# Attention section of the raw Bass ViT kernel: filler matmuls between the score, attend and extraction phases, split attend order on the Tensor engine, and a later weight rounding on the Vector engine

A Trainium2 kernel in raw Bass, reviewed for correctness before it was run.

## The reference

~~~python
import numpy as np
import jax
import jax.numpy as jnp
def _softmax(x, axis=-1):
    return jax.nn.softmax(x, axis=axis)
def _gelu(x):
    return jax.nn.gelu(x, approximate=True)
def _silu(x):
    return jax.nn.silu(x)
def _sigmoid(x):
    return jax.nn.sigmoid(x)
def _layernorm(x, axis=-1, eps=1e-05):
    m = jnp.mean(x, axis=axis, keepdims=True)
    v = jnp.var(x, axis=axis, keepdims=True)
    return (x - m) / jnp.sqrt(v + eps)
def _scatter_add(tgt, idx, src, axis=0):
    return tgt.at[idx].add(src)
def _segment_sum(src, seg, n):
    return jax.ops.segment_sum(src, seg, n)
kernel_name = 'mk_vit_tower_postln_d1_tok_img768_r4_ac5911'
def setup_inputs(seed: int=0):
    np.random.seed(seed)
    _w = jnp.asarray
    def _rec_inputs():
        import jax
        import jax.numpy as jnp
        _rk = jax.random.key(seed)
        x = -0.00040386 + 0.999972 * jax.random.normal(jax.random.fold_in(_rk, 1), (32, 64, 64, 3), jnp.float32)
        return x
    x = _rec_inputs()
    def _L0_tok_setup():
        import jax, jax.numpy as jnp
        import numpy as np
        IMG = 64
        PATCH = 16
        C = 3
        D = 192
        NP_ = (IMG // PATCH) ** 2
        B = 64
        def _patchify(x):
            Bn, H, Wd, Cn = x.shape
            hp, wp = (H // PATCH, Wd // PATCH)
            x = x.reshape(Bn, hp, PATCH, wp, PATCH, Cn)
            x = x.transpose(0, 1, 3, 2, 4, 5)
            return x.reshape(Bn, hp * wp, PATCH * PATCH * Cn)
        key = jax.random.key(seed)
        k1, k2, k3 = jax.random.split(key, 3)
        x = jax.random.normal(k1, (B, IMG, IMG, C), dtype=jnp.float32)
        patch_dim = C * PATCH * PATCH
        W = jax.random.normal(k2, (patch_dim, D), dtype=jnp.float32) / np.sqrt(patch_dim)
        b = jnp.zeros((D,), dtype=jnp.float32)
        pos_emb = jax.random.normal(k3, (NP_, D), dtype=jnp.float32) * 0.02
        return {'x': x, 'W': W, 'b': b, 'pos_emb': pos_emb}
    _L0_tok_all = _L0_tok_setup()
    _L0_tok_in = {k: v for k, v in _L0_tok_all.items() if k in ('W', 'b', 'pos_emb')}
    del _L0_tok_all
    def _L0_attn_setup():
        import jax, jax.numpy as jnp
        import numpy as np
        SEQ, BATCH, EMBED = (512, 4, 192)
        NUM_HEADS = 12
        HEAD_DIM = EMBED // NUM_HEADS
        SCALING = HEAD_DIM ** (-0.5)
        key = jax.random.key(seed)
        ks = jax.random.split(key, 9)
        std = 0.02
        d = {'x': jax.random.normal(ks[0], (SEQ, BATCH, EMBED), dtype=jnp.float32)}
        for i, n in enumerate(['q', 'k', 'v', 'out']):
            d[f'W{n}'] = jax.random.normal(ks[1 + 2 * i], (EMBED, EMBED), dtype=jnp.float32) * std
            d[f'b{n}'] = jax.random.normal(ks[2 + 2 * i], (EMBED,), dtype=jnp.float32) * std
        return d
    _L0_attn_all = _L0_attn_setup()
    _L0_attn_in = {k: v for k, v in _L0_attn_all.items() if k in ('Wq', 'bq', 'Wk', 'bk', 'Wv', 'bv', 'Wout', 'bout')}
    del _L0_attn_all
    def _L0_ffn_setup():
        import jax, jax.numpy as jnp
        import numpy as np
        E = 8
        K = 2
        D = 192
        I = 768
        B, S = (2, 512)
        key = jax.random.key(seed)
        ks = jax.random.split(key, 8)
        x = jax.random.normal(ks[0], (B, S, D), dtype=jnp.float32)
        W1 = jax.random.normal(ks[1], (E, D, I), dtype=jnp.float32) * 0.02
        b1 = jnp.zeros((E, I), dtype=jnp.float32)
        W2 = jax.random.normal(ks[2], (E, I, D), dtype=jnp.float32) * 0.02
        b2 = jnp.zeros((E, D), dtype=jnp.float32)
        Wr = jax.random.normal(ks[3], (D, E), dtype=jnp.float32) * 0.02
        br = jnp.zeros((E,), dtype=jnp.float32)
        return {'x': x, 'W1': W1, 'b1': b1, 'W2': W2, 'b2': b2, 'Wr': Wr, 'br': br}
    _L0_ffn_all = _L0_ffn_setup()
    _L0_ffn_in = {k: v for k, v in _L0_ffn_all.items() if k in ('W1', 'b1', 'W2', 'b2', 'Wr', 'br')}
    del _L0_ffn_all
    return {'x': x, 'L0_tok_W': _L0_tok_in['W'], 'L0_tok_b': _L0_tok_in['b'], 'L0_tok_pos_emb': _L0_tok_in['pos_emb'], 'L0_attn_Wq': _L0_attn_in['Wq'], 'L0_attn_bq': _L0_attn_in['bq'], 'L0_attn_Wk': _L0_attn_in['Wk'], 'L0_attn_bk': _L0_attn_in['bk'], 'L0_attn_Wv': _L0_attn_in['Wv'], 'L0_attn_bv': _L0_attn_in['bv'], 'L0_attn_Wout': _L0_attn_in['Wout'], 'L0_attn_bout': _L0_attn_in['bout'], 'L0_ffn_W1': _L0_ffn_in['W1'], 'L0_ffn_b1': _L0_ffn_in['b1'], 'L0_ffn_W2': _L0_ffn_in['W2'], 'L0_ffn_b2': _L0_ffn_in['b2'], 'L0_ffn_Wr': _L0_ffn_in['Wr'], 'L0_ffn_br': _L0_ffn_in['br']}
def reference(x, L0_tok_W, L0_tok_b, L0_tok_pos_emb, L0_attn_Wq, L0_attn_bq, L0_attn_Wk, L0_attn_bk, L0_attn_Wv, L0_attn_bv, L0_attn_Wout, L0_attn_bout, L0_ffn_W1, L0_ffn_b1, L0_ffn_W2, L0_ffn_b2, L0_ffn_Wr, L0_ffn_br):
    import jax
    import jax.numpy as jnp
    def _L0_tok_ref(x, W, b, pos_emb):
        import jax, jax.numpy as jnp
        import numpy as np
        IMG = 64
        PATCH = 16
        C = 3
        D = 192
        NP_ = (IMG // PATCH) ** 2
        B = 64
        def _patchify(x):
            Bn, H, Wd, Cn = x.shape
            hp, wp = (H // PATCH, Wd // PATCH)
            x = x.reshape(Bn, hp, PATCH, wp, PATCH, Cn)
            x = x.transpose(0, 1, 3, 2, 4, 5)
            return x.reshape(Bn, hp * wp, PATCH * PATCH * Cn)
        patches = _patchify(x)
        proj = jnp.einsum('bnd,de->bne', patches, W) + b
        return proj + pos_emb[None, :, :]
    def _L0_attn_ref(x, Wq, bq, Wk, bk, Wv, bv, Wout, bout):
        import jax, jax.numpy as jnp
        import numpy as np
        SEQ, BATCH, EMBED = (512, 4, 192)
        NUM_HEADS = 12
        HEAD_DIM = EMBED // NUM_HEADS
        SCALING = HEAD_DIM ** (-0.5)
        T, B, E = x.shape
        H, Dh = (NUM_HEADS, HEAD_DIM)
        q = (x @ Wq.T + bq) * SCALING
        k = x @ Wk.T + bk
        v = x @ Wv.T + bv
        q = q.reshape(T, B * H, Dh).transpose(1, 0, 2)
        k = k.reshape(T, B * H, Dh).transpose(1, 0, 2)
        v = v.reshape(T, B * H, Dh).transpose(1, 0, 2)
        scores = jnp.einsum('bqd,bkd->bqk', q, k)
        probs = jax.nn.softmax(scores.astype(jnp.float32), axis=-1).astype(scores.dtype)
        attn = jnp.einsum('bqk,bkd->bqd', probs, v)
        attn = attn.transpose(1, 0, 2).reshape(T, B, E)
        return attn @ Wout.T + bout
    def _L0_ffn_ref(x, W1, b1, W2, b2, Wr, br):
        import jax, jax.numpy as jnp
        import numpy as np
        E = 8
        K = 2
        D = 192
        I = 768
        B, S = (2, 512)
        Bv, Sv, Dv = x.shape
        xf = x.reshape(-1, Dv)
        logits = xf @ Wr + br
        gates = jax.nn.softmax(logits, axis=-1)
        top_g, top_i = jax.lax.top_k(gates, K)
        out = jnp.zeros_like(xf)
        for e in range(E):
            w_e = jnp.sum(top_g * (top_i == e), axis=-1)
            h = jax.nn.gelu(xf @ W1[e] + b1[e], approximate=False)
            y = h @ W2[e] + b2[e]
            out = out + w_e[:, None] * y
        return out.reshape(Bv, Sv, Dv)
    h = _L0_tok_ref(x, L0_tok_W, L0_tok_b, L0_tok_pos_emb)
    h = _layernorm(h + _L0_attn_ref(h, L0_attn_Wq, L0_attn_bq, L0_attn_Wk, L0_attn_bk, L0_attn_Wv, L0_attn_bv, L0_attn_Wout, L0_attn_bout), axis=-1)
    h = _layernorm(h + _L0_ffn_ref(h, L0_ffn_W1, L0_ffn_b1, L0_ffn_W2, L0_ffn_b2, L0_ffn_Wr, L0_ffn_br), axis=-1)
    return h
_drawn_inputs = setup_inputs
def setup_inputs(seed=0):
    import zlib
    import numpy as np
    out = dict(_drawn_inputs(seed))
    spreads = {'L0_tok_b': (0.0, 0.1),
     'L0_ffn_b1': (0.0, 0.8),
     'L0_ffn_b2': (0.0, 0.309),
     'L0_ffn_br': (0.0, 0.331)}
    factors = {'L0_tok_pos_emb': 2.764,
     'L0_attn_Wq': 8.0,
     'L0_attn_bq': 8.0,
     'L0_attn_Wk': 8.0,
     'L0_attn_bk': 8.0,
     'L0_attn_Wv': 3.346,
     'L0_attn_bv': 8.0,
     'L0_attn_Wout': 3.262,
     'L0_ffn_W1': 2.774}
    for name, (base, spread) in spreads.items():
        noise = np.random.default_rng([zlib.crc32(name.encode()), seed]).standard_normal(out[name].shape)
        drawn = base * np.exp(spread * noise) if base else spread * noise
        out[name] = jnp.asarray(drawn.astype(out[name].dtype))
    for name, factor in factors.items():
        out[name] = (out[name] * factor).astype(out[name].dtype)
    return out
~~~

## The kernel before

This version passed the check below.

Parts that the change does not touch are left out, as marked.

~~~python
from contextlib import ExitStack
import concourse.bass as bass
from concourse import mybir
F32 = mybir.dt.float32
F32R = mybir.dt.float32r
U32 = mybir.dt.uint32
ALU = mybir.AluOpType
ACT = mybir.ActivationFunctionType
AX = mybir.AxisListType.X
P = 128
PATCH = 16
CHANNELS = 3
HEADS = 12
TOP_K = 2
LN_EPS = 1e-5
BANK = 512
WARM_START, WARM_NORM, WARM_COPY = 10, 8, 3
def build(nc, x, tok_w, tok_b, pos, wq, bq, wk, bk, wv, bv, wout, bout, w1, b1, w2, b2, wr, br, out):
    IMGS, SIDE = x.shape[0], x.shape[1]
    E = tok_w.shape[1]
    NP = SIDE // PATCH
    PATCHES = NP * NP
    TOKENS = IMGS * PATCHES
    PATCH_DIM = PATCH * PATCH * CHANNELS
    RUN = PATCH * CHANNELS
    KC = PATCH_DIM // P
    HD = E // HEADS
    EH = E // 2
    PAIR = 2 * HD
    RT = P // PAIR
    EA, EB = P, E - P
    EXPERTS, HID = w1.shape[0], w1.shape[2]
    HT = HID // P
    HALF = TOKENS // 2
    SCALE = float(HD) ** -0.5
    AS = NP * 2 * IMGS
    BS = AS // 2
    SC = AS + BS
    SLOTS = SC // IMGS
    assert NP * IMGS == P and KC * P == PATCH_DIM and 2 * EB == P and PAIR == IMGS and RT == NP
    assert HEADS * HD == E and EB == 2 * PAIR
    assert EXPERTS == 8 and TOKENS == BANK and NP == 4 and HT == 6
    W1A, W1B = slice(0, HID), slice(HID, 2 * HID)
    with ExitStack() as ctx:
        def sb(name, shape, dt=F32):
            return ctx.enter_context(nc.sbuf_tensor(name, shape, dt))
        def sem(name):
            return ctx.enter_context(nc.semaphore(name))
        low = ctx.enter_context(nc.psum_tensor("banks_0_3", [P, 4, BANK], F32))
        high = ctx.enter_context(nc.psum_tensor("banks_4_7", [P, 4, BANK], F32))
        bank = [(low if i < 4 else high)[:, i % 4, :] for i in range(8)]
        ident = sb("ident", [P, P])
        pos_bc = sb("pos_bc", [P, NP, E])
        tokb_bc = sb("tokb_bc", [P, E])
        pos_bias = sb("pos_bias", [P, NP, E])
        w_nat = [sb(f"{n}_nat", [EH, 2, E]) for n in ("wq", "wk", "wv", "wout")]
        wT = [sb(f"{n}T", [EH, 2, E]) for n in ("wq", "wk", "wv")]
        woutT_a = sb("woutT_a", [EA, E])
        woutT_b = sb("woutT_b", [P, E])
        BROWS = EXPERTS * HT + 4
        QA, QB, KA, KB = range(EXPERTS * HT, BROWS)
        bias_rows = sb("bias_rows", [BROWS, P])
        bias_cols = sb("bias_cols", [P, BROWS])
        bout_bc = sb("bout_bc", [P, E])
        bv_bc = sb("bv_bc", [P, E])
        br_bc = sb("br_bc", [P, EXPERTS])
        b2_sb = sb("b2_sb", [EXPERTS, E])
        wr_a = sb("wr_a", [EA, EXPERTS])
        wr_b = sb("wr_b", [EB, EXPERTS])
        in_block = sb("in_block", [P, RT, 2])
        in_block2 = sb("in_block2", [P, 2, 2])
        is_head = sb("is_head", [P, 2])
        eps = sb("eps", [P, 1])
# ... lines 74 to 76 left out
        hT = sb("hT", [EH, 2, TOKENS])
        row_max = sb("row_max", [P, RT, SLOTS])
        row_sum = sb("row_sum", [P, RT, SLOTS])
        row_inv = sb("row_inv", [P, RT, SLOTS])
        attnT_a = sb("attnT_a", [EA, TOKENS])
        attnT_b = sb("attnT_b", [P, TOKENS])
        y1 = sb("y1", [P, NP, E])
# ... lines 84 to 116 left out
        def stage(scope):
            return lambda name, shape: scope.enter_context(nc.sbuf_tensor(name, shape, F32))
# ... lines 119 to 124 left out
        with ExitStack() as attention:
            of = stage(attention)
            q_a = of("q_a", [P, TOKENS])
            q_b = of("q_b", [P, HALF])
            k_exp_a = of("k_exp_a", [P, PATCHES, 2, IMGS])
            k_exp_b = of("k_exp_b", [P, PATCHES // 2, 2, IMGS])
            shifted = of("shifted", [P, RT, SC])
            expd = of("expd", [P, RT, SC])
            prob = of("prob", [P, RT, SC])
            probT = of("probT", [P, RT, SC])
            attn_first = of("attn_first", [P, TOKENS])
            v_raw = of("v_raw", [P, NP, E])
            v_tok = of("v_tok", [P, NP, E])
        RAW = 3
        h_raw = [sb(f"h_raw{i}", [P, TOKENS]) for i in range(RAW)]
# ... lines 140 to 168 left out
        smax = sem("smax")
        ssub = sem("ssub")
        sexp = sem("sexp")
        ssum = sem("ssum")
        sinv = sem("sinv")
        prob_ready = sem("prob_ready")
        probT_ready = sem("probT_ready")
        attn_done = sem("attn_done")
        attn_step = sem("attn_step")
        attnT_ready = sem("attnT_ready")
# ... lines 179 to 208 left out
        out_ready = sem("out_ready")
        x_src = x.rearrange("b (hp i) w c -> hp b (i w c)", hp=NP)
        x_half = xin.shape[1] // 2
        x_runs = xin[:, :].rearrange("p (s i wp r) -> p s wp i r", s=2, i=PATCH // 2, wp=NP)
        x_pack_runs = x_pack[:, :, :].rearrange("p wp (s i r) -> p s wp i r", s=2, i=PATCH // 2)
        tokw_src = tok_w.rearrange("(c p) e -> p c e", p=P)
        out_dst = out.rearrange("b (hp wp) e -> wp hp b e", hp=NP)
        w2_src = w2.rearrange("e (t p) d -> e p t d", p=P)
        T_X = [0, 1, 2, 5, 6, 7]
        T_WQ, T_WK, T_BIAS, T_H, T_WV, T_WOUT = 3, 4, 8, 9, 11, 12
# ... lines 219 to 221 left out
        def tile_bank(t, par):
            return (t + 2 * par) % 4
        ORDER = [("up", 0), ("up", 1), ("down", 0), ("up", 2), ("down", 1), ("up", 3), ("up", 4),
                 ("down", 2), ("up", 5), ("down", 3)]
        def by_patch(a):
            return a.rearrange("p (wp hp q) -> p hp wp q", wp=NP, hp=NP)
        block = ctx.enter_context(nc.Block())
        @block.sync
        def _(sp):
            for half in range(2):
                cols = slice(x_half * half, x_half * (half + 1))
                sp.dma_start(xin[:, cols], x_src[:, :, cols]) \
                    .then_inc(x_in[half], 16)
                chunks = slice(KC // 2 * half, KC // 2 * (half + 1))
                sp.dma_start(tokw_sb[:, chunks, :], tokw_src[:, chunks, :]).then_inc(tokw_in[half], 16)
            sp.dma_start(bias_rows[0:EXPERTS * HT, :],
                         b1.rearrange("e (t p) -> (e t) p", p=P)).then_inc(bias_in, 16)
            for row, src in ((QA, bq), (KA, bk)):
                src = src.unsqueeze(0)
                sp.dma_start(bias_rows[row:row + 1, :], src[:, 0:EA]).then_inc(bias_in, 16)
                sp.dma_start(bias_rows[row + 1:row + 2, :].rearrange("p (a e) -> p a e", a=2),
                             src[:, EA:E].unsqueeze(1).broadcast_to([1, 2, EB])) \
                    .then_inc(bias_in, 16)
            for n, w in ((2, wv), (3, wout)):
                sp.dma_start(w_nat[n][:, :, :], w.rearrange("(c p) e -> p c e", p=EH)) \
                    .then_inc(w_in[n], 16)
            def load_w1(e, slot):
                sp.dma_start(raw1[slot][:, W1A], w1[e, 0:EA, :]).then_inc(raw1_in[slot], 16)
                for half in range(2):
                    sp.dma_start(raw1[slot][EB * half:EB * (half + 1), W1B], w1[e, EA:E, :]) \
                        .then_inc(raw1_in[slot], 16)
            def load_w2(e, slot):
# ... lines 254 to 270 left out
        def _(pool):
            steps = [0]
            def chain(ins):
                steps[0] += 1
                ins.then_inc(pool_step, 1)
                pool.wait_ge(pool_step, steps[0])
            chain(nc.gpsimd.memset(ident[:, :], 0.0))
            nc.gpsimd.affine_select(out=ident[:, :], in_=ident[:, :], compare_op=ALU.not_equal,
                                    fill=1.0, base=0, pattern=[[-1, P]],
                                    channel_multiplier=1).then_inc(ident_ready, 1)
            for hp in range(NP):
                pool.dma_start(pos_bc[IMGS * hp:IMGS * (hp + 1), :, :].rearrange("p w e -> p (w e)"),
                               pos[NP * hp:NP * (hp + 1), :].rearrange("w e -> (w e)")
                               .partition_broadcast(IMGS)).then_inc(pos_in, 16)
            pool.dma_start(tokb_bc[:, :], tok_b.partition_broadcast(P)).then_inc(pos_in, 16)
            chain(nc.gpsimd.memset(in_block[:, :, :], 1.0))
            chain(nc.gpsimd.affine_select(out=in_block[:, :, :], in_=in_block[:, :, :],
                                          compare_op=ALU.is_ge, fill=0.0, base=0,
                                          pattern=[[-PAIR, RT], [-HD, 2]], channel_multiplier=1))
            chain(nc.gpsimd.affine_select(out=in_block[:, :, :], in_=in_block[:, :, :],
                                          compare_op=ALU.is_ge, fill=0.0, base=HD - 1,
                                          pattern=[[PAIR, RT], [HD, 2]], channel_multiplier=-1))
            chain(nc.gpsimd.tensor_tensor(in_block2[:, :, :], in_block[:, 0:2, :],
                                          in_block[:, 2:4, :], ALU.add))
            chain(nc.gpsimd.tensor_tensor(is_head[:, :], in_block2[:, 0, :], in_block2[:, 1, :],
                                          ALU.add))
            chain(nc.gpsimd.iota(expert_no[:, :], pattern=[[1, EXPERTS]], base=0,
                                 channel_multiplier=0, allow_small_or_imprecise_dtypes=True))
            nc.gpsimd.memset(eps[:, :], LN_EPS).then_inc(masks_ready, 1)
            pool.dma_start(bv_bc[:, :], bv.partition_broadcast(P)).then_inc(small_in, 16)
            pool.dma_start(bout_bc[:, :], bout.partition_broadcast(P)).then_inc(small_in, 16)
            pool.dma_start(br_bc[:, :], br.partition_broadcast(P)).then_inc(small_in, 16)
            pool.dma_start(b2_sb[:, :], b2).then_inc(small_in, 16)
            pool.dma_start(wr_a[:, :], wr[0:EA, :]).then_inc(small_in, 16)
            pool.dma_start(wr_b[:, :], wr[EA:E, :]).then_inc(small_in, 16)
            def split_w1(slot, e):
                pool.wait_ge(w1_hi_ready, e + 1)
# ... lines 308 to 330 left out
            pool.wait_ge(v_raw_ready, NP)
            nc.gpsimd.tensor_tensor(v_tok[:, :, :], v_raw[:, :, :],
                                    bv_bc[:, :].unsqueeze(1).broadcast_to([P, NP, E]),
                                    ALU.add).then_inc(v_ready, 1)
            for r in range(RT):
                pool.wait_ge(sinv, r + 1)
                nc.gpsimd.tensor_tensor(
                    prob[:, r, :].rearrange("p (a k) -> p a k", k=IMGS),
                    expd[:, r, :].rearrange("p (a k) -> p a k", k=IMGS),
                    row_inv[:, r, :].unsqueeze(2).broadcast_to([P, SLOTS, IMGS]),
                    ALU.mult).then_inc(prob_ready, 1)
            split_w1(1, 1)
# ... lines 343 to 349 left out
        def _(act):
# ... lines 351 to 376 left out
            for wp in range(NP):
                act.wait_ge(v_done, wp + 1)
                nc.scalar.copy(v_raw[:, wp, :], bank[4 + wp][:, 0:E]).then_inc(v_raw_ready, 1)
            for r in range(RT):
                act.wait_ge(ssub, r + 1)
                nc.scalar.activation(expd[:, r, :], shifted[:, r, :], ACT.Exp,
                                     scale=SCALE).then_inc(sexp, 1)
            act.wait_ge(attn_done, 1)
            tail = low[0:EB, :, 0:AS].rearrange("p hp (wp h q) -> p hp wp h q", h=2, q=IMGS)
            for h in range(2):
                nc.scalar.activation(by_patch(attnT_b[EB * h:EB * (h + 1), :]), tail[:, :, :, h, :],
# ... lines 388 to 430 left out
        def _(dve):
# ... lines 432 to 435 left out
            dve.wait_ge(ident_ready, 1)
            def hi_w1(slot, landed):
                dve.wait_ge(raw1_in[slot], landed)
                nc.vector.tensor_copy(w1_hi[slot][:, :], raw1[slot][:, :]).then_inc(w1_hi_ready, 1)
# ... lines 440 to 450 left out
            take_item(T_WQ, wT[0][:, :, :].rearrange("p c e -> p (c e)"), bank[3][0:EH, 0:2 * E])
            pack(1)
            take_item(5, xT[:, 3, :], bank[1])
            take_item(7, xT[:, 5, :], bank[3])
            dve.wait_ge(pos_ready, 1)
            for wp in range(NP):
                dve.wait_ge(h_done, wp + 1)
                nc.vector.tensor_tensor(h_tok[:, wp, :], bank[4 + wp][:, 0:E], pos_bias[:, wp, :],
                                        ALU.add).then_inc(h_dve, 1)
            take_item(T_H, hT[:, 0, :], bank[T_H % 4][0:EH, :])
            take_item(T_WV, wT[2][:, :, :].rearrange("p c e -> p (c e)"),
                      bank[T_WV % 4][0:EH, 0:2 * E])
            hi_w1(0, 48)
            dve.wait_ge(masks_ready, 1)
            dve.wait_ge(tp_act, T_BIAS // 2 + 1)
            def expand_k(dst, src, col):
                for h in range(2):
                    ins = nc.vector.tensor_scalar(dst[:, :, h, :],
                                                  src.rearrange("p (a k) -> p a k", k=IMGS),
                                                  bias_cols[:, col:col + 1],
                                                  is_head[:, h:h + 1], ALU.add, ALU.mult)
                ins.then_inc(k_ready, 1)
            dve.wait_ge(qk_done, 2)
            expand_k(k_exp_a, bank[1], KA)
            dve.wait_ge(qk_done, 4)
            expand_k(k_exp_b, bank[3][:, 0:HALF], KB)
            def shift(r):
                scores = bank[r][:, 0:SC].rearrange("p (a k) -> p a k", k=IMGS)
                dve.wait_ge(score_done, r + 1)
                nc.vector.tensor_reduce(row_max[:, r, :], scores, AX, ALU.max).then_inc(smax, 1)
                dve.wait_ge(smax, r + 1)
                nc.vector.tensor_tensor(
                    shifted[:, r, :].rearrange("p (a k) -> p a k", k=IMGS), scores,
                    row_max[:, r, :].unsqueeze(2).broadcast_to([P, SLOTS, IMGS]),
                    ALU.subtract).then_inc(ssub, 1)
            def invert(r):
                dve.wait_ge(sexp, r + 1)
                nc.vector.tensor_reduce(row_sum[:, r, :],
                                        expd[:, r, :].rearrange("p (a k) -> p a k", k=IMGS),
                                        AX, ALU.add).then_inc(ssum, 1)
                dve.wait_ge(ssum, r + 1)
                nc.vector.reciprocal(row_inv[:, r, :], row_sum[:, r, :]).then_inc(sinv, 1)
            def turn(r):
                dve.wait_ge(prob_ready, r + 1)
                nc.vector.transpose(probT[:, r, :], prob[:, r, :]).then_inc(probT_ready, 1)
            shift(0)
            shift(1)
            invert(0)
            shift(2)
            invert(1)
            turn(0)
            shift(3)
            invert(2)
            turn(1)
            invert(3)
            turn(2)
            hi_w1(1, 48)
            turn(3)
            both = high[:, :, 0:AS].rearrange("p hp (wp h q) -> p hp wp h q", h=2, q=IMGS)
            dve.wait_ge(attn_done, 2)
            nc.vector.tensor_scalar(by_patch(attn_first[:, :]), both[:, :, :, 0, :], is_head[:, 0:1],
                                    None, ALU.mult).then_inc(attn_step, 1)
            dve.wait_ge(attn_step, 1)
            for wp in range(NP):
                nc.vector.scalar_tensor_tensor(
                    out=by_patch(attnT_a[:, :])[:, :, wp, :], in0=both[:, :, wp, 1, :],
                    scalar=is_head[:, 1:2], in1=by_patch(attn_first[:, :])[:, :, wp, :],
                    op0=ALU.mult, op1=ALU.add).then_inc(attnT_ready, 1)
            hi_w2(0, 16)
            def add1(wp):
                dve.wait_ge(proj_done, wp + 1)
                nc.vector.tensor_tensor(y1[:, wp, :], bank[wp][:, 0:E], h_bout[:, wp, :],
                                        ALU.add).then_inc(y1_ready, 1)
            def moments(y, y_sem, wp, norm):
                dve.wait_ge(y_sem, wp + 1)
                nc.vector.bn_stats(stats[:, wp, :], y[:, wp, :]).then_inc(stats_ready, 1)
                dve.wait_ge(stats_ready, NP * norm + wp + 1)
                nc.vector.bn_aggr(mv[:, wp, :], stats[:, wp, :]).then_inc(mv_ready, 1)
            def scale(dst, y, wp, norm):
                dve.wait_ge(ln_std, NP * norm + wp + 1)
                nc.vector.reciprocal(rstd[:, wp:wp + 1], std[:, wp:wp + 1]).then_inc(rstd_ready, 1)
                dve.wait_ge(rstd_ready, NP * norm + wp + 1)
                return nc.vector.tensor_scalar(dst[:, wp, :], y[:, wp, :], mv[:, wp, 0:1],
                                               rstd[:, wp:wp + 1], ALU.subtract, ALU.mult)
            dve.wait_ge(hb_ready, 1)
            add1(0)
            add1(1)
            moments(y1, y1_ready, 0, 0)
            moments(y1, y1_ready, 1, 0)
            add1(2)
            scale(x1, y1, 0, 0).then_inc(x1_ready, 1)
            moments(y1, y1_ready, 2, 0)
            add1(3)
            scale(x1, y1, 1, 0).then_inc(x1_ready, 1)
            moments(y1, y1_ready, 3, 0)
            scale(x1, y1, 2, 0).then_inc(x1_ready, 1)
            scale(x1, y1, 3, 0).then_inc(x1_ready, 1)
            dve.wait_ge(x1T_done, 1)
            nc.vector.tensor_copy(xb[:, :], bank[5]).then_inc(x_copied, 1)
            nc.vector.tensor_copy(xb_hi[:, :], bank[5]).then_inc(xb_hi_ready, 1)
            dve.wait_ge(x_copied, 2)
            dve.wait_ge(xa_hi_ready, 1)
            nc.vector.tensor_tensor(xa_lo[:, :], xa[:, :], xa_hi[:, :].bitcast(F32),
                                    ALU.subtract).then_inc(xlo_ready, 1)
            dve.wait_ge(xb_hi_ready, 1)
            nc.vector.tensor_tensor(xb_lo[:, :], xb[:, :], xb_hi[:, :].bitcast(F32),
                                    ALU.subtract).then_inc(xlo_ready, 1)
            rt_count = [1]
            def rt_step(ins, wait=True):
                rt_count[0] += 1
                ins.then_inc(rt, 1)
                if wait:
                    dve.wait_ge(rt, rt_count[0])
            def by_tile(a):
                return a.unsqueeze(2).broadcast_to([P, NP, EXPERTS])
            dve.wait_ge(logit_done, 1)
            rt_step(nc.vector.tensor_tensor(
                logit[:, :, :], bank[6][:, 0:NP * EXPERTS].rearrange("p (a e) -> p a e", a=NP),
                br_bc[:, :].unsqueeze(1).broadcast_to([P, NP, EXPERTS]), ALU.add))
            nc.vector.tensor_reduce(lmax[:, :], logit[:, :, :], AX, ALU.max).then_inc(lmax_ready, 1)
            dve.wait_ge(lmax_ready, 1)
            rt_step(nc.vector.tensor_tensor(lshift[:, :, :], logit[:, :, :], by_tile(lmax[:, :]),
                                            ALU.subtract), wait=False)
            def h_split(t, par, gelus):
                dve.wait_ge(gelu_done, gelus)
                nc.vector.tensor_tensor(h_lo[par][:, t, :], h_raw[t % RAW][:, :],
# ... lines 577 to 598 left out
                    out=chosen[:, wp, :], in0=expert_no[:, :], scalar=top_no[:, wp, 1:2],
                    in1=first[:, wp, :], op0=ALU.is_equal, op1=ALU.add), wait=False)
            dve.wait_ge(rt, rt_count[0])
            rt_step(nc.vector.tensor_tensor(gate_u[:, :, :], lexp[:, :, :], chosen[:, :, :],
                                            ALU.mult))
            nc.vector.tensor_tensor(gate[:, :, :], gate_u[:, :, :], by_tile(linv[:, :]),
                                    ALU.mult).then_inc(gate_ready, 1)
            for t in range(2, 5):
                h_split(t, 0, 2 * (t + 1))
            dve.wait_ge(gateT_done, 1)
            nc.vector.tensor_copy(gateT[:, :], bank[5][0:EXPERTS, :]).then_inc(gateT_ready, 1)
            h_split(5, 0, 12)
            for wp in range(NP):
                dve.wait_ge(s2_done, wp + 1)
                nc.vector.tensor_tensor(acc[:, wp, 0, :], bank[4 + wp][:, 0:E], x1[:, wp, :],
                                        ALU.add).then_inc(acc_ready, 1)
            dve.wait_ge(gate_ready, 1)
            def combine(e, wp):
                dve.wait_ge(s2_done, e * NP + (NP + wp + 1))
                dve.wait_ge(acc_ready, e * NP + (wp + 1))
                nc.vector.scalar_tensor_tensor(
                    out=acc[:, wp, :, :].rearrange("p a e -> p (a e)"), in0=bank[4 + wp][:, 0:2 * E],
                    scalar=gate[:, wp, bass.ds(e, 1)],
                    in1=acc[:, wp, :, :].rearrange("p a e -> p (a e)"),
                    op0=ALU.mult, op1=ALU.add).then_inc(acc_ready, 1)
            def step(e, par, landed1, landed2):
                if landed1 is not None:
                    hi_w1(par, landed1)
                hi_w2(1 - par, landed2)
                for kind, k in ORDER:
                    if kind == "up":
                        h_split(k, 1 - par, (e * HT + (HT + k + 1)) * 2)
                    else:
                        combine(e, k)
            with dve.Fori(0, (EXPERTS - 2) // 2) as i:
                step(i * 2, 0, (i + 2) * 48, (i + 1) * 16)
                step(i * 2 + 1, 1, (i + 2) * 48, (i + 2) * 16)
            step(EXPERTS - 2, 0, None, 16 * (EXPERTS // 2))
            for wp in range(NP):
                combine(EXPERTS - 1, wp)
                dve.wait_ge(acc_ready, EXPERTS * NP + wp + 1)
                nc.vector.tensor_tensor(y2[:, wp, :], acc[:, wp, 0, :], acc[:, wp, 1, :],
                                        ALU.add).then_inc(y2_ready, 1)
                moments(y2, y2_ready, wp, 1)
                scale(y_out, y2, wp, 1).then_inc(out_ready, 1)
        @block.tensor
        def _(pe):
            def item(n, outs_ins):
                wait_item_slot(pe, n)
                for o, i_ in outs_ins:
                    k = i_.shape[0]
                    mm = pe.transpose(o, i_, ident[0:k, 0:k])
                mm.then_inc(tp_full, 1)
            pe.wait_ge(ident_ready, 1)
            def warm(n):
                for _ in range(n):
                    pe.matmul(bank[7][:, 0:P], ident[:, :], ident[:, :], start=True, stop=True)
            warm(WARM_START)
            def turn_w(n, w):
                pe.wait_ge(w_in[w], 16)
                item(n, [(bank[n % 4][0:EH, E * ci + EH * co:E * ci + EH * (co + 1)],
                          w_nat[w][:, co, EH * ci:EH * (ci + 1)]) for ci in range(2) for co in range(2)])
            def turn_x(c):
                item(T_X[c], [(bank[T_X[c] % 4][:, P * wp:P * (wp + 1)],
                               x_pack[:, wp, P * c:P * (c + 1)]) for wp in range(NP)])
            def embed(c):
                n = T_X[c]
                pe.wait_ge(tp_dve if n % 2 else tp_act, n // 2 + 1)
                for wp in range(NP):
                    mm = pe.matmul(bank[4 + wp][:, 0:E], xT[:, c, P * wp:P * (wp + 1)],
                                   tokw_sb[:, c, :], start=(c == 0), stop=(c == KC - 1))
                    if c == KC - 1:
                        mm.then_inc(h_done, 1)
            pe.wait_ge(pack_ready, NP)
            turn_x(0)
            turn_x(1)
            turn_x(2)
            pe.wait_ge(tokw_in[0], 16)
            embed(0)
            embed(1)
            turn_w(T_WQ, 0)
            embed(2)
            turn_w(T_WK, 1)
            pe.wait_ge(pack_ready, 2 * NP)
            turn_x(3)
            turn_x(4)
            turn_x(5)
            pe.wait_ge(tokw_in[1], 16)
            embed(3)
            pe.wait_ge(bias_in, 16 * 5)
            item(T_BIAS, [(bank[T_BIAS % 4][:, 0:BROWS], bias_rows[:, :])])
            embed(4)
            embed(5)
            pe.wait_ge(h_dve, NP)
            for ci in range(2):
                n = T_H + ci
                item(n, [(bank[n % 4][0:EH, P * wp:P * (wp + 1)],
                          h_tok[:, wp, EH * ci:EH * (ci + 1)]) for wp in range(NP)])
            turn_w(T_WV, 2)
            pe.wait_ge(w_in[3], 16)
            wait_item_slot(pe, T_WOUT)
            for half in range(2):
                for co in range(2):
                    pe.matmul(bank[T_WOUT % 4][EB * half:EB * (half + 1),
                                               E + EH * co:E + EH * (co + 1)],
                              w_nat[3][:, co, EA:E], ident[0:EH, 0:EH], start=True, stop=True)
            item(T_WOUT, [(bank[T_WOUT % 4][:, EH * co:EH * (co + 1)], w_nat[3][:, co, 0:EA])
                          for co in range(2)])
            pe.wait_ge(tp_dve, T_H // 2 + 1)
            pe.wait_ge(tp_act, (T_H + 1) // 2 + 1)
            pe.wait_ge(tp_act, T_WOUT // 2 + 1)
            for n, w in ((0, 0), (1, 1)):
                for ci in range(2):
                    mm = pe.matmul(bank[n][:, :], wT[w][:, ci, 0:EA], hT[:, ci, :],
                                   start=(ci == 0), stop=(ci == 1))
                mm.then_inc(qk_done, 1)
            pe.wait_ge(tp_dve, T_WV // 2 + 1)
            for n, w in ((2, 0), (3, 1)):
                for half in range(2):
                    for ci in range(2):
                        mm = pe.matmul(bank[n][EB * half:EB * (half + 1), 0:HALF],
                                       wT[w][:, ci, EA:E], hT[:, ci, HALF * half:HALF * (half + 1)],
                                       start=(ci == 0), stop=(ci == 1))
                mm.then_inc(qk_done, 1)
            for wp in range(NP):
                for ci in range(2):
                    mm = pe.matmul(bank[4 + wp][:, 0:E], hT[:, ci, P * wp:P * (wp + 1)],
                                   wT[2][:, ci, :], start=(ci == 0), stop=(ci == 1))
                mm.then_inc(v_done, 1)
            pe.wait_ge(q_ready, 2)
            pe.wait_ge(k_ready, 2)
            for r in range(RT):
                rows = slice(PAIR * r, PAIR * (r + 1))
                for wp in range(NP):
                    for hp in range(NP):
                        a = wp * NP + hp
                        pe.matmul(bank[r][IMGS * hp:IMGS * (hp + 1), 2 * IMGS * wp:2 * IMGS * (wp + 1)],
                                  q_a[rows, IMGS * a:IMGS * (a + 1)],
                                  k_exp_a[rows, a, :, :].rearrange("p h k -> p (h k)"),
                                  start=True, stop=True)
                for w in range(NP // 2):
                    for hp in range(NP):
                        a = w * NP + hp
                        at = AS + 2 * IMGS * w
                        mm = pe.matmul(bank[r][IMGS * hp:IMGS * (hp + 1), at:at + 2 * IMGS],
                                       q_b[rows, IMGS * a:IMGS * (a + 1)],
                                       k_exp_b[rows, a, :, :].rearrange("p h k -> p (h k)"),
                                       start=True, stop=True)
                mm.then_inc(score_done, 1)
            pe.wait_ge(v_ready, 1)
            pe.wait_ge(ssub, RT)
            def attend(r):
                pe.wait_ge(probT_ready, r + 1)
                out_rows = slice(PAIR * r, PAIR * (r + 1))
                half, pair = divmod(r, 2)
                for w in range(NP // 2):
                    wp = NP // 2 * half + w
                    at = AS + 2 * IMGS * w
                    for hp in range(NP):
                        rows = slice(IMGS * hp, IMGS * (hp + 1))
                        last_b = pe.matmul(bank[hp][PAIR * pair:PAIR * (pair + 1),
                                                    2 * IMGS * wp:2 * IMGS * (wp + 1)],
                                           v_tok[rows, wp, EA + PAIR * pair:EA + PAIR * (pair + 1)],
                                           probT[rows, r, at:at + 2 * IMGS], start=True, stop=True)
                for wp in range(NP):
                    cols = slice(2 * IMGS * wp, 2 * IMGS * (wp + 1))
                    for hp in range(NP):
                        rows = slice(IMGS * hp, IMGS * (hp + 1))
                        last_a = pe.matmul(bank[4 + hp][out_rows, cols],
                                           v_tok[rows, wp, PAIR * r:PAIR * (r + 1)],
                                           probT[rows, r, cols], start=True, stop=True)
                return last_b, last_a
            for r in range(RT):
                last_b, last_a = attend(r)
            last_b.then_inc(attn_done, 1)
            last_a.then_inc(attn_done, 1)
            for wp in range(NP):
                tok = slice(P * wp, P * (wp + 1))
                pe.wait_ge(attnT_ready, wp + 1)
                pe.wait_ge(attnT_b_ready, 2)
                pe.matmul(bank[wp][:, 0:E], attnT_b[:, tok], woutT_b[:, :], start=True, stop=False)
                pe.matmul(bank[wp][:, 0:E], attnT_a[:, tok], woutT_a[:, :], start=False, stop=True) \
                    .then_inc(proj_done, 1)
            warm(WARM_NORM)
            for wp in range(NP):
                cols = slice(P * wp, P * (wp + 1))
                pe.wait_ge(x1_ready, wp + 1)
                for half in range(2):
                    pe.matmul(bank[5][EB * half:EB * (half + 1), cols], x1[:, wp, EA:E],
                              ident[:, :], start=True, stop=True)
                head = pe.transpose(bank[4][:, cols], x1[:, wp, 0:EA], ident[:, :])
            head.then_inc(x1T_done, 1)
            warm(WARM_COPY)
            pe.wait_ge(x_copied, 2)
            for wp in range(NP):
                tok = slice(P * wp, P * (wp + 1))
                dst = bank[6][:, EXPERTS * wp:EXPERTS * (wp + 1)]
                pe.matmul(dst, xa[:, tok], wr_a[:, :], start=True, stop=False)
                mm = pe.matmul(dst, xb[0:EB, tok], wr_b[:, :], start=False, stop=True)
            mm.then_inc(logit_done, 1)
            def up(t, par, first=False):
                b = bank[tile_bank(t, par)][:, :]
                cols = slice(P * t, P * (t + 1))
                tail = slice(HID + P * t, HID + P * (t + 1))
                pe.matmul(b, w1_hi[par][:, cols], xa_hi[:, :], start=True, stop=False)
                pe.matmul(b, w1_lo[par][:, cols], xa_hi[:, :], start=False, stop=False)
                pe.matmul(b, w1_hi[par][:, tail], xb_hi[:, :], start=False, stop=False)
                if first:
                    pe.wait_ge(xlo_ready, 2)
                pe.matmul(b, w1_hi[par][:, cols], xa_lo[:, :], start=False, stop=False)
                pe.matmul(b, w1_hi[par][:, tail], xb_lo[:, :], start=False, stop=True) \
                    .then_inc(s1_done, 1)
            def down(wp, par):
                tok = slice(P * wp, P * (wp + 1))
                def hi(t, start=False, stop=False):
                    return pe.matmul(bank[4 + wp][:, 0:2 * E], h_hi[par][:, t, tok],
                                     w2_s[par][:, t, :, :].rearrange("p a e -> p (a e)"),
                                     start=start, stop=stop, skip_group_check=True)
                hi(0, start=True)
                for t in range(HT):
                    pe.matmul(bank[4 + wp][:, 0:E], h_lo[par][:, t, tok], w2_s[par][:, t, 0, :],
                              start=False, stop=False, skip_group_check=True)
                    if t > 0:
                        mm = hi(t, stop=(t == HT - 1))
                mm.then_inc(s2_done, 1)
            pe.wait_ge(xa_hi_ready, 1)
            pe.wait_ge(xb_hi_ready, 1)
            pe.wait_ge(w1_lo_ready, 2)
            for t in range(HT):
                if t >= 4:
                    pe.wait_ge(gelu_done, 2 * (t - 4 + 1))
                up(t, 0, first=(t == 0))
                if t == 4:
                    pe.wait_ge(gate_ready, 1)
                    for wp in range(NP):
                        mm = pe.matmul(bank[5][0:EXPERTS, P * wp:P * (wp + 1)], gate[:, wp, :],
                                       ident[:, :], start=True, stop=True)
                    mm.then_inc(gateT_done, 1)
            pe.wait_ge(gateT_ready, 1)
            for wp in range(NP):
                pe.matmul(bank[4 + wp][:, 0:E], gateT[:, P * wp:P * (wp + 1)], b2_sb[:, :],
                          start=True, stop=True).then_inc(s2_done, 1)
            def step(e, par):
                for kind, k in ORDER:
# ... lines 843 to 862 left out
_INS = ["x", "L0_tok_W", "L0_tok_b", "L0_tok_pos_emb", "L0_attn_Wq", "L0_attn_bq", "L0_attn_Wk",
        "L0_attn_bk", "L0_attn_Wv", "L0_attn_bv", "L0_attn_Wout", "L0_attn_bout", "L0_ffn_W1",
        "L0_ffn_b1", "L0_ffn_W2", "L0_ffn_b2", "L0_ffn_Wr", "L0_ffn_br"]
def kernel(**inputs):
# ... lines 867 to 871 left out
    for name in _INS:
        a = np.ascontiguousarray(inputs[name])
        arrays[f"in_{name}_dram"] = a
        args.append(nc.dram_tensor(f"in_{name}_dram", a.shape, mybir.dt.from_np(a.dtype),
# ... lines 876 to 878 left out
    out = nc.dram_tensor("out_0_dram", shape, F32, kind="ExternalOutput").ap()
    build(nc, *args, out)
    r = run_bass_kernel_spmd(nc, [arrays], core_ids=[0])
    return r.results[0]["out_0_dram"]
~~~

## The change

The change keeps the PE array clock warm through the softmax and extraction gaps by issuing short identity matmuls into unused columns of bank 7. It splits `attend` into a main part and a tail, so that the main part for the first heads can start before all the scores have been shifted out of banks 0 to 3. On the Vector engine, `hi_w1(1, 48)` moves behind the attention extraction so that it no longer delays `turn(3)`. The arithmetic of the kernel is meant to stay the same.

~~~diff
--- before.py
+++ after.py
@@ -13,9 +13,14 @@
 HEADS = 12
 TOP_K = 2
 LN_EPS = 1e-5
 BANK = 512
-WARM_START, WARM_NORM, WARM_COPY = 10, 8, 3
+WARM_START = 10
+WARM_SCORES = (2, 2, 2, 12)
+WARM_ATTEND = 2
+WARM_EXTRACT = 7
+WARM_NORM = 8
+WARM_COPY = 3
 def build(nc, x, tok_w, tok_b, pos, wq, bq, wk, bk, wv, bv, wout, bout, w1, b1, w2, b2, wr, br, out):
     IMGS, SIDE = x.shape[0], x.shape[1]
     E = tok_w.shape[1]
     NP = SIDE // PATCH
@@ -503,9 +508,8 @@
             invert(2)
             turn(1)
             invert(3)
             turn(2)
-            hi_w1(1, 48)
             turn(3)
             both = high[:, :, 0:AS].rearrange("p hp (wp h q) -> p hp wp h q", h=2, q=IMGS)
             dve.wait_ge(attn_done, 2)
             nc.vector.tensor_scalar(by_patch(attn_first[:, :]), both[:, :, :, 0, :], is_head[:, 0:1],
@@ -516,8 +520,9 @@
                     out=by_patch(attnT_a[:, :])[:, :, wp, :], in0=both[:, :, wp, 1, :],
                     scalar=is_head[:, 1:2], in1=by_patch(attn_first[:, :])[:, :, wp, :],
                     op0=ALU.mult, op1=ALU.add).then_inc(attnT_ready, 1)
             hi_w2(0, 16)
+            hi_w1(1, 48)
             def add1(wp):
                 dve.wait_ge(proj_done, wp + 1)
                 nc.vector.tensor_tensor(y1[:, wp, :], bank[wp][:, 0:E], h_bout[:, wp, :],
                                         ALU.add).then_inc(y1_ready, 1)
@@ -651,9 +656,10 @@
                 mm.then_inc(tp_full, 1)
             pe.wait_ge(ident_ready, 1)
             def warm(n):
                 for _ in range(n):
-                    pe.matmul(bank[7][:, 0:P], ident[:, :], ident[:, :], start=True, stop=True)
+                    pe.matmul(bank[7][:, BANK - P:BANK], ident[:, :], ident[:, :], start=True,
+                              stop=True)
             warm(WARM_START)
             def turn_w(n, w):
                 pe.wait_ge(w_in[w], 16)
                 item(n, [(bank[n % 4][0:EH, E * ci + EH * co:E * ci + EH * (co + 1)],
@@ -744,35 +750,46 @@
                                        q_b[rows, IMGS * a:IMGS * (a + 1)],
                                        k_exp_b[rows, a, :, :].rearrange("p h k -> p (h k)"),
                                        start=True, stop=True)
                 mm.then_inc(score_done, 1)
+                warm(WARM_SCORES[r])
             pe.wait_ge(v_ready, 1)
-            pe.wait_ge(ssub, RT)
             def attend(r):
                 pe.wait_ge(probT_ready, r + 1)
-                out_rows = slice(PAIR * r, PAIR * (r + 1))
+                for wp in range(NP):
+                    cols = slice(2 * IMGS * wp, 2 * IMGS * (wp + 1))
+                    for hp in range(NP):
+                        rows = slice(IMGS * hp, IMGS * (hp + 1))
+                        mm = pe.matmul(bank[4 + hp][PAIR * r:PAIR * (r + 1), cols],
+                                       v_tok[rows, wp, PAIR * r:PAIR * (r + 1)],
+                                       probT[rows, r, cols], start=True, stop=True)
+                return mm
+            def attend_tail(r):
                 half, pair = divmod(r, 2)
                 for w in range(NP // 2):
                     wp = NP // 2 * half + w
                     at = AS + 2 * IMGS * w
                     for hp in range(NP):
                         rows = slice(IMGS * hp, IMGS * (hp + 1))
-                        last_b = pe.matmul(bank[hp][PAIR * pair:PAIR * (pair + 1),
-                                                    2 * IMGS * wp:2 * IMGS * (wp + 1)],
-                                           v_tok[rows, wp, EA + PAIR * pair:EA + PAIR * (pair + 1)],
-                                           probT[rows, r, at:at + 2 * IMGS], start=True, stop=True)
-                for wp in range(NP):
-                    cols = slice(2 * IMGS * wp, 2 * IMGS * (wp + 1))
-                    for hp in range(NP):
-                        rows = slice(IMGS * hp, IMGS * (hp + 1))
-                        last_a = pe.matmul(bank[4 + hp][out_rows, cols],
-                                           v_tok[rows, wp, PAIR * r:PAIR * (r + 1)],
-                                           probT[rows, r, cols], start=True, stop=True)
-                return last_b, last_a
-            for r in range(RT):
-                last_b, last_a = attend(r)
-            last_b.then_inc(attn_done, 1)
-            last_a.then_inc(attn_done, 1)
+                        mm = pe.matmul(bank[hp][PAIR * pair:PAIR * (pair + 1),
+                                                2 * IMGS * wp:2 * IMGS * (wp + 1)],
+                                       v_tok[rows, wp, EA + PAIR * pair:EA + PAIR * (pair + 1)],
+                                       probT[rows, r, at:at + 2 * IMGS], start=True, stop=True)
+                return mm
+            attend(0)
+            warm(WARM_ATTEND)
+            attend(1)
+            pe.wait_ge(ssub, RT)
+            attend_tail(0)
+            attend_tail(1)
+            warm(WARM_ATTEND)
+            attend(2)
+            attend_tail(2)
+            warm(WARM_ATTEND)
+            pe.wait_ge(probT_ready, RT)
+            attend_tail(3).then_inc(attn_done, 1)
+            attend(3).then_inc(attn_done, 1)
+            warm(WARM_EXTRACT)
             for wp in range(NP):
                 tok = slice(P * wp, P * (wp + 1))
                 pe.wait_ge(attnT_ready, wp + 1)
                 pe.wait_ge(attnT_b_ready, 2)
~~~

## The check

The check is the build for the chip, then a run in the instruction-level simulator with its race detector on. The run must end, and the outputs must be finite and agree with the reference within bounds. The ways it can end:

A. it passes
B. a data race: two accesses to the same memory (SBUF, PSUM or DRAM) that nothing orders, a PSUM bank conflict among them
C. a semaphore race: a wait that different increments can meet, or an increment or clear that is not ordered with a wait and can change what the wait sees
D. deadlock or hang: instructions wait on each other for ever, whether the build finds the cycle, the simulator stops, or the run times out
E. NaN or inf turns up in an output or on the way
F. wrong values: finite, but they differ from the reference by more than the check allows
G. a read of memory that was never written or still holds another tile's data, or an access out of bounds
H. the build refuses the kernel: no space, an operand or instruction that the hardware rules do not allow, or a check of the builder such as low-precision accumulation
I. the chip stops the program with an error

## The review, before the run

**Bank 7 and the filler matmuls (highest risk).** `warm` now writes `bank[7][:, BANK - P:BANK]`, which is columns 384 to 511 on all 128 partitions. It used to run only where no other engine used bank 7. It now also runs after each score group (2+2+2+12), three times between attends (2 each), and 7 times after the last attend.

*After the last attend.* `attend(3).then_inc(attn_done, 1)` is followed directly by `warm(WARM_EXTRACT)`. The Vector engine wakes on `dve.wait_ge(attn_done, 2)` and reads `both = high[:, :, 0:AS]`. AS is 4·2·32 = 256, so for hp = 3 it reads columns 0 to 255 of bank 7, on all four quadrants. The four `scalar_tensor_tensor` calls read it again.

PE does not wait for any of these reads until `attnT_ready`, which comes after the seven fillers. The columns are disjoint, but the bank and the quadrants are the same, and nothing orders PE's writes with the reads. The Trainium skill's "PSUM — Partial Sum Buffer" page says that a TensorE write and a VectorE read collide on bank × quadrant, disjoint columns included.

*After the scores.* ACT evacuates V with `nc.scalar.copy(v_raw[:, wp, :], bank[4 + wp][:, 0:E])`. At wp = 3 that reads bank 7. PE learns that the copy is done only through `v_ready`, and `pe.wait_ge(v_ready, 1)` stands after the whole score loop. All 18 score fillers come before it. `q_ready` and `k_ready` do not cover the V copy in the code shown. This is a second unordered pair on the same bank.

*Between attends.* `v_ready` has passed and the Vector engine does not read the high banks until `attn_done` reaches 2. Only PE touches bank 7, so these six are safe.

*Previous version.* Wherever the code is visible, it kept engines apart by whole banks. `warm(WARM_NORM)` came after `attnT_ready` had reached 4, and `warm(WARM_COPY)` ran while banks 4 and 5 were being read. Passing before therefore says nothing in favour of sharing a bank by columns.

**Accumulation bits.** Each filler has `start=True` and clears the written-bits of bank 7. Every attend matmul is its own `start=True, stop=True` group, and V's two-matmul groups are closed before the scores. No partial sum is lost, and columns 0 to 255 keep their data.

**Attend order.** `attend(r)` writes banks 4 to 7 after `v_ready`, so V has been evacuated. `attend_tail` writes banks 0 to 3, and the first one follows `pe.wait_ge(ssub, RT)`, so all four score banks have been read. Each tail comes after a sufficient `probT_ready` wait. Tail 3 uses `pe.wait_ge(probT_ready, RT)`.

**`attn_done`.** The first increment is on the last tail matmul and the second on the last main matmul. Both are on PE and in order. ACT's wait for 1 covers all tails, and the Vector engine's wait for 2 covers everything.

**Deadlock.** The Vector engine runs `shift(3)` before `turn(1)`, and neither needs an attend result. PE's `ssub` wait after `attend(1)` can therefore be met.

**Moved `hi_w1(1, 48)`.** It remains the second increment of `w1_hi_ready`, so `split_w1(1, 1)` still waits for 2. Nothing visible that the Vector engine needs before it depends on that split. It also stays ahead of `dve.wait_ge(hb_ready, 1)`.

**Indices and numerics.** Rows, columns and operands of the attend matmuls are unchanged by the split. `BANK - P` = 384 stays within the bank. `WARM_SCORES` has four entries for RT = 4. `ident` is final before the first use.

**Least trusted place:** `warm(WARM_EXTRACT)` against the Vector engine's reads of `both`. The remaining doubt is whether the detector works by bank or only by overlapping bytes.

A 18%, B 76%, C 1%, D 1%, E 0.5%, F 1%, G 1%, H 1%, I 0.5%.

Forecast: B.

## The result

The version failed with a data race.

~~~text
PsumBankConflict: PSUM bank conflict (core 0): PE WRITE(banks_4_7) and the earlier Activation READ(banks_4_7) both use PSUM bank 7, partitions 0-31, and nothing orders them: the earlier instruction is Activation instruction #18 and engine PE is only synchronized with Activation instructions through #14. Two engines may not access one 2048-byte PSUM bank within the same 32-partition quadrant at the same time, reads included and whether or not their bytes overlap (here partitions 0-127 on Activation and 0-127 on PE): the bank is one single-ported RAM per partition and the hardware does not arbitrate. On trn2 the NEFF runs to completion and NRT reports TRAINIUM_NC_ERROR_TYPE_PSUM_COLLISION (NRT_EXEC_COMPLETED_WITH_ERR, code 1004), a colliding read can return corrupted data and a colliding Activation or DVE write is mostly dropped; measured for every pairing of a PE write, an Activation read or write and a DVE read or write in one block, clean across quadrants and across banks. Order the two with a semaphore wait, or put them on different banks. (neuron-cc's scheduler fences such pairs, in a pass concourse does not run; Tile serializes the accesses to each PSUM bank.)
Prior Instruction I-265 : ACT TensorCopy wait:S[v_done]>=4 out=[dt.float32@v_raw_set+576:[[768, 128], [1, 192]]] in=[dt.float32@banks_4_7_set+1536:[[2048, 128], [1, 192]]]  update:S[v_raw_ready]++1
Current Instruction I-1148 :  PE Matmult out=[dt.float32@banks_4_7_set+1920:[[2048, 128], [1, 128]]] in=[dt.float32@ident_set:[[128, 128], [1, 128]], dt.float32@ident_set:[[128, 128], [1, 128]]] start_tensor_calc=True stop_tensor_calc=True tile_size=(128, 128) tile_position=(0, 0) 
~~~

## The repair

A later version passed the same check. Against the failing version:

~~~diff
--- before.py
+++ after.py
@@ -649,22 +649,22 @@
         @block.tensor
         def _(pe):
             def item(n, outs_ins):
                 wait_item_slot(pe, n)
                 for o, i_ in outs_ins:
                     k = i_.shape[0]
                     mm = pe.transpose(o, i_, ident[0:k, 0:k])
                 mm.then_inc(tp_full, 1)
             pe.wait_ge(ident_ready, 1)
-            def warm(n):
+            def warm(n, b=bank[7], row=0):
                 for _ in range(n):
-                    pe.matmul(bank[7][:, BANK - P:BANK], ident[:, :], ident[:, :], start=True,
-                              stop=True)
+                    pe.matmul(b[row:P, BANK - P:BANK], ident[:, row:P], ident[:, :],
+                              start=True, stop=True)
             warm(WARM_START)
             def turn_w(n, w):
                 pe.wait_ge(w_in[w], 16)
                 item(n, [(bank[n % 4][0:EH, E * ci + EH * co:E * ci + EH * (co + 1)],
                           w_nat[w][:, co, EH * ci:EH * (ci + 1)]) for ci in range(2) for co in range(2)])
             def turn_x(c):
                 item(T_X[c], [(bank[T_X[c] % 4][:, P * wp:P * (wp + 1)],
                                x_pack[:, wp, P * c:P * (c + 1)]) for wp in range(NP)])
             def embed(c):
@@ -745,19 +745,21 @@
                 for w in range(NP // 2):
                     for hp in range(NP):
                         a = w * NP + hp
                         at = AS + 2 * IMGS * w
                         mm = pe.matmul(bank[r][IMGS * hp:IMGS * (hp + 1), at:at + 2 * IMGS],
                                        q_b[rows, IMGS * a:IMGS * (a + 1)],
                                        k_exp_b[rows, a, :, :].rearrange("p h k -> p (h k)"),
                                        start=True, stop=True)
                 mm.then_inc(score_done, 1)
-                warm(WARM_SCORES[r])
+                if r == 0:
+                    pe.wait_ge(v_raw_ready, 1)
+                warm(WARM_SCORES[r], bank[4])
             pe.wait_ge(v_ready, 1)
             def attend(r):
                 pe.wait_ge(probT_ready, r + 1)
                 for wp in range(NP):
                     cols = slice(2 * IMGS * wp, 2 * IMGS * (wp + 1))
                     for hp in range(NP):
                         rows = slice(IMGS * hp, IMGS * (hp + 1))
                         mm = pe.matmul(bank[4 + hp][PAIR * r:PAIR * (r + 1), cols],
                                        v_tok[rows, wp, PAIR * r:PAIR * (r + 1)],
@@ -770,31 +772,31 @@
                     at = AS + 2 * IMGS * w
                     for hp in range(NP):
                         rows = slice(IMGS * hp, IMGS * (hp + 1))
                         mm = pe.matmul(bank[hp][PAIR * pair:PAIR * (pair + 1),
                                                 2 * IMGS * wp:2 * IMGS * (wp + 1)],
                                        v_tok[rows, wp, EA + PAIR * pair:EA + PAIR * (pair + 1)],
                                        probT[rows, r, at:at + 2 * IMGS], start=True, stop=True)
                 return mm
             attend(0)
-            warm(WARM_ATTEND)
+            warm(WARM_ATTEND, bank[4])
             attend(1)
             pe.wait_ge(ssub, RT)
             attend_tail(0)
             attend_tail(1)
-            warm(WARM_ATTEND)
+            warm(WARM_ATTEND, bank[4])
             attend(2)
             attend_tail(2)
-            warm(WARM_ATTEND)
+            warm(WARM_ATTEND, bank[4])
             pe.wait_ge(probT_ready, RT)
             attend_tail(3).then_inc(attn_done, 1)
             attend(3).then_inc(attn_done, 1)
-            warm(WARM_EXTRACT)
+            warm(WARM_EXTRACT, bank[0], EB)
             for wp in range(NP):
                 tok = slice(P * wp, P * (wp + 1))
                 pe.wait_ge(attnT_ready, wp + 1)
                 pe.wait_ge(attnT_b_ready, 2)
                 pe.matmul(bank[wp][:, 0:E], attnT_b[:, tok], woutT_b[:, :], start=True, stop=False)
                 pe.matmul(bank[wp][:, 0:E], attnT_a[:, tok], woutT_a[:, :], start=False, stop=True) \
                     .then_inc(proj_done, 1)
             warm(WARM_NORM)
             for wp in range(NP):
~~~

## Which parts matter

Each of these was run through the same check:

- only the part of the repair at lines 658 to 661 (from `def warm(n):`) of the failing version: failed with a data race, as before
- the repair without its part at lines 754 to 754 (from `warm(WARM_SCORES[r])`) of the failing version: failed with a data race, as before
- the repair without its part at lines 779 to 779 (from `warm(WARM_ATTEND)`) of the failing version: passed the check
- the repair without its part at lines 784 to 787 (from `warm(WARM_ATTEND)`) of the failing version: passed the check
- the repair without its part at lines 791 to 791 (from `warm(WARM_EXTRACT)`) of the failing version: failed with a data race ("PsumBankConflict: PSUM bank conflict (core 0): DVE READ(banks_4_7) and the earlier PE WRITE(banks_4_7) both use PSUM bank 7, partitions 0-31, and nothing orders them: the earlier instruction is PE instruction #325 and engine DVE is only synchronized with PE instructions through #321. Two engines may not access one 2048-byte PSUM bank within the same 32-partition quadrant at the same time, reads included and whether or not their bytes overlap (here partitions 0-127 on PE and 0-127 on DVE): the bank is one single-ported RAM per partition and the hardware d")

## Why

**The pair the tool names.** The prior instruction is the ACT copy into `v_raw_set+576` from `banks_4_7_set+1536`. Since 576 is 3·192 and 1536 is 3·512, it is the wp = 3 trip of `nc.scalar.copy(v_raw[:, wp, :], bank[4 + wp][:, 0:E])`, reading columns 0 to 191 of bank 7. The current instruction is a PE matmul of `ident` by `ident` into `banks_4_7_set+1920`. That is 1536 + 384, so it is a filler from `warm`, writing columns 384 to 511 of bank 7. The bytes are disjoint, but the bank and quadrants are shared.

**Why nothing orders them.** PE issues the V matmuls, waits for `q_ready` and `k_ready`, and runs the score loop, which now contains `warm(WARM_SCORES[r])`. The first visible PE wait that follows from the V copies goes through `v_raw_ready`, then Pool's add, then `pe.wait_ge(v_ready, 1)`, which stands after that loop. The tool says PE is synchronized with Activation through #14, while the copy is #18. The loop issues one copy per trip, so #15 to #18 fit the four V copies. The operands do not show which of the 18 score fillers was caught, because they all have the same operands.

**A second pair.** With `warm(WARM_EXTRACT)` left unrepaired, the check fails on a DVE read of bank 7 against PE #325, with DVE ordered only through PE #321. PE's matmuls and transposes count out as follows:
- 105 run through the V projection.
- The scores add 96 and their fillers add 18, giving 219.
- The attends add 96 and their fillers add 6, giving 321.

So #321 is the last matmul of `attend(3)`, which carries the second `attn_done`. #325 is the fourth of the seven extraction fillers. The Vector engine wakes on `attn_done` and reads `both` from banks 4 to 7, and nothing keeps PE from still writing bank 7 then. That message is cut off, so which of the reads of `both` it names is not shown.

**What removes the fault.**
- The part at line 754 adds `pe.wait_ge(v_raw_ready, 1)` and moves the score fillers to `bank[4]`. ACT increments `v_raw_ready` in order, so a value of 1 means that bank 4 has been copied out. The copies still running read banks 5 to 7. Without this part the check fails as before.
- The part at line 791, `warm(WARM_EXTRACT, bank[0], EB)`, writes partitions 64 to 127 of bank 0. ACT's `tail` reads `low[0:EB, ...]`, which is partitions 0 to 63, and the Vector engine reads banks 4 to 7. Its earlier score reads of bank 0 are behind `pe.wait_ge(ssub, RT)`.
- The new `warm(n, b=bank[7], row=0)` only carries these arguments. Alone it issues the same instructions as before, and it fails as before.

These changes order or separate the accesses, so they cure the fault and do not merely silence the check.

**What has nothing to do with it.** Each of the two parts that move the `WARM_ATTEND` fillers can be dropped on its own and the check still passes. Those fillers come after `v_ready` and before the second `attn_done`. Dropping both parts together is not run. The repair leaves the split of `attend` and the moved `hi_w1(1, 48)` as they were. Keeping the score fillers in bank 7 behind a wait for `v_raw_ready` to reach NP is not run.

## On a chip

Yes, whenever the accesses overlap in time. The skill's PSUM page and the tool message both say that a PE write against an Activation or DVE read on one bank and quadrant raises `PSUM_COLLISION` (status 1004) and can corrupt the read, disjoint columns included; here that would damage V or the attention output. Whether the timing on a chip would make these two pairs overlap is not shown.

## The review in hindsight

The forecast of B was right. The deciding step was to list the readers of bank 7 at each new call of `warm` and to ask what PE waits for before it. The review found both pairs and called the `WARM_ATTEND` fillers safe, and the partial runs confirm all three judgements.

The review's order differs from the tool's, though both places were real faults. The review named "`warm(WARM_EXTRACT)` against the Vector engine's reads of `both`" as the least trusted place and treated the V copy as the second pair. The tool stopped on the V copy, whose filler comes first in PE's program order: `warm(WARM_SCORES[r])` precedes every attend. Taking the fillers in code order would have put it first.

The review also kept 18% for A because of a doubt "whether the detector works by bank or only by overlapping bytes". It had already cited the page that makes this a hardware rule by bank and quadrant. The result settles that the check goes by bank and quadrant too.

## What to carry to other kernels

When filler matmuls are put into new places, treat each call as a real PSUM write: list every engine that may still read or write that bank and quadrant, and find the wait that PE has already passed. Choosing unused columns does not separate two engines; check that the accesses use different banks or quadrants, or that a semaphore wait orders them. A wait that protects a bank only after a loop does not protect writes added inside the loop. An increment on the last real matmul does not order the fillers issued behind it.
